# Transformer layer: token embedding, two attentions, routed mixture of experts, final feed-forward

A Trainium2 kernel in raw Bass, and a series of changes to it. Each change is traced through the code, then its result is given.

The kernel handles 32 sequences of 96 tokens as 16 pairs, and each compute engine runs a software pipeline of turns in which `at(n, k, stage)` works on pair `n - k`. Hand-written semaphores order the engines; counts such as `ya_ev`, `t_ev` and the three `big` counts say when a PSUM bank has been read and may be used again. SP loads the weights, writes zeros over `rows_dram` in 16 fills of two stores each, and stores the residual rows of each pair to `x_dram`. GPSIMD scatters each token's row into its two experts' parts of `rows_dram`, behind the fills that cover it. After the pairs come shared-expert stages and tiles of 128 rows, which go through expert weights held in a ring of 16 slots, and mixture and output stages end the work.

## The inputs

The reference program's inputs, by name, type and shape:

~~~text
x: int32 [32, 96]
L0_tok_emb: float32 [8000, 128]
L0_tok_Wq: float32 [128, 128]
L0_tok_bq: float32 [128]
L0_tok_Wk: float32 [128, 128]
L0_tok_bk: float32 [128]
L0_tok_Wv: float32 [128, 128]
L0_tok_bv: float32 [128]
L0_tok_attn_scale: float32 [128]
L0_tok_Wo: float32 [128, 128]
L0_tok_bo: float32 [128]
L0_tok_g1: float32 [128]
L0_tok_beta1: float32 [128]
L0_tok_W1: float32 [128, 512]
L0_tok_bf1: float32 [512]
L0_tok_W2: float32 [512, 128]
L0_tok_bf2: float32 [128]
L0_tok_g2: float32 [128]
L0_tok_beta2: float32 [128]
L0_attn_Wq: float32 [1024, 128]
L0_attn_Wk: float32 [1024, 128]
L0_attn_Wv: float32 [1024, 128]
L0_attn_Wo: float32 [128, 1024]
L0_ffn_ln1_g: float32 [128]
L0_ffn_ln1_b: float32 [128]
L0_ffn_Wr: float32 [128, 64]
L0_ffn_codebook: float32 [64, 64]
L0_ffn_W1: float32 [64, 128, 512]
L0_ffn_b1: float32 [64, 512]
L0_ffn_W2: float32 [64, 512, 128]
L0_ffn_b2: float32 [64, 128]
L0_ffn_Ws1: float32 [128, 256]
L0_ffn_bs1: float32 [256]
L0_ffn_Ws2: float32 [256, 128]
L0_ffn_bs2: float32 [128]
L0_ffn_ffln_g: float32 [128]
L0_ffn_ffln_b: float32 [128]
L0_ffn_Wf1: float32 [128, 512]
L0_ffn_bf1: float32 [512]
L0_ffn_Wf2: float32 [512, 128]
L0_ffn_bf2: float32 [128]
~~~

## The kernel

This version passes the check below. Parts that the changes do not touch are left out, as marked.

~~~python
from contextlib import ExitStack
import concourse.bass as bass
import numpy as np
from concourse import mybir
F32 = mybir.dt.float32
BF16 = mybir.dt.bfloat16
I32 = mybir.dt.int32
U32 = mybir.dt.uint32
ACT = mybir.ActivationFunctionType
ALU = mybir.AluOpType
AX = mybir.AxisListType
B, N, D = 32, 96, 128
G = 2
PAIRS = B // G
TN = G * N
T = B * N
VOCAB, DFF, H = 8000, 512, 8
FC = DFF // D
E, DR, TOPK, DSH = 64, 64, 2, 256
SC2 = DSH // D
TILE = 128
SLOTS = 16
ROWS_AHEAD = 8
BLOCK = 8
FIXED = 49
LEAST = 3
MOST = -(-((T * TOPK - E) // TILE + E - FIXED) // BLOCK)
MAXT = FIXED + MOST * BLOCK
RESULT_SEMS = 8
SINGLE = 4
ROWS4, TILES3 = 4, 3
NT = T // TILE
NB = NT // G
NBT = G * TILE
RELAY = BLOCK + 1
PAGES = E * T // TILE
FILLS = PAIRS
FILLS_AHEAD = 4
HALF = T // FILLS // 2
DC = D + 1
NO_ID = 8192
SHARED_LATE = 4
RESIDUALS = 3
ROWS_FIRST = 1
QG = 4
SPLIT = 2
QM = N // (QG * SPLIT)
CQ = 3
CPB = QM // CQ
CH = G * CPB
CW = SPLIT * QG * CQ * N
TRING = 4
EARLY = 2
VC = D + 2
EPS_TOK, EPS = 1e-6, 1e-5
SCALE = 1.0 / float(D) ** 0.5
TEMP = 0.7
SHARED = 0.25
MASKED = 2.0 ** 100
WCOLS = 2 * DFF + FC + D
ROWS = ["bo", "g2", "beta2", "bs2", "fbf2"]
FIRST, PAST = -1, PAIRS + 6
SHARED_EARLY = 3
BIG_ORDER = [
# ... lines 65 to 69 left out
T_ORDER = [
    (2, "p1_turn"), (5, "tn_turn"), (3, "xa_turn"), (0, "xs_turn"), (2, "x1_turn"),
]
YA_ORDER = [
    (3, "ffn2"), (2, "attend1"), (5, "router"), (5, "logits"), (1, "v_rows"), (5, "ranks"),
]
def known(value):
    return isinstance(value, int)
def wait(eng, sem, value):
    if value > 0:
        eng.wait_ge(sem, value)
def in_turns(body):
    for n in range(FIRST, PAST):
        body(n)
def at(n, k, stage, *which):
    if 0 <= n - k < PAIRS:
        stage(n - k, *which)
def at_end(n, k, stage, *which):
    if n - k == PAIRS - 1:
        stage(*which)
# ... lines 90 to 96 left out
BIG_USE, T_USE, YA_USE = (numbered(order) for order in (BIG_ORDER, T_ORDER, YA_ORDER))
for j in range(SHARED_EARLY, NB - SHARED_LATE):
    BIG_USE[f"shared {j}", PAIRS - 1] = len(BIG_USE)
def program(nc, io, out):
    with ExitStack() as ctx:
        def sb(name, shape, dt=F32):
            return ctx.enter_context(nc.sbuf_tensor(name, shape, dt))
        def ps(name):
            return ctx.enter_context(nc.psum_tensor(name, [128, 512], F32))
        rows_dram = nc.dram_tensor("rows_dram", ((PAGES + 1) * TILE, DC), F32).ap()
        x_dram = nc.dram_tensor("x_dram", (T, D), F32).ap()
        eo_dram = nc.dram_tensor("eo_dram", (TOPK * T, D), F32).ap()
# ... lines 109 to 244 left out
        fve = sb("fve", [128, G])
        frstd = sb("frstd", [128, G])
        b_s, b_qk, b_o, b_t, b_y = ps("b_s"), ps("b_qk"), ps("b_o"), ps("b_t"), ps("b_y")
        big = [ps("big0"), ps("big1"), ps("big2")]
        p_score = b_s[:, 0:SPLIT * N].rearrange("p (s n) -> p s n", s=SPLIT)
        p_q = b_qk[:, 0:TN]
        p_k = b_qk[:, TN:2 * TN]
        p_vp = b_y[0:N, 0:G * D].rearrange("p (g n) -> p g n", g=G)
        p_rT = b_y[0:DR, 0:TN]
        p_lg = b_y[0:N, 288:288 + G * E].rearrange("p (g e) -> p g e", g=G)
        p_att = b_y[0:N, 0:G * VC].rearrange("p (g n) -> p g n", g=G)
        p_y = b_y[0:N, 0:G * D].rearrange("p (g n) -> p g n", g=G)
        p_ranks = b_y[0:N, 320:320 + G * E]
        p_rank = p_ranks.rearrange("p (g n) -> p g n", g=G)
        p_o = b_o[0:N, 0:G * D].rearrange("p (g n) -> p g n", g=G)
        s = {n: ctx.enter_context(nc.semaphore("s_" + n)) for n in [
            "ids", "ld_a", "ld_b", "late", "consts", "gate", "pool_c", "setup_mm", "setup",
            "raw_mm", "raw_ev", "emb0", "emb1", "emb2", "xs", "kept", "xs_t", "qk", "queries", "add", "tanh", "score",
            "nmax", "exp1", "p1t", "vp", "att", "x1h", "x1_t", "x1T", "f", "y2",
            "h0_rows", "xa", "xa_t", "hg", "hv", "s2", "rs2", "pn",
            "nmax2", "halved", "t2", "o_init", "att2", "res", "tn", "tn_t", "r", "lg",
            "hot", "ohs", "cum", "oh", "rank_ps", "slot", "tid", "scat", "gap_e", "chain",
            "big0_ev", "big1_ev", "big2_ev", "t_ev", "ya_ev",
            *[f"{m}_{n}" for m in ("var", "rstd") for n in ("x1", "x2", "h0", "h1")],
            "x_st", "relaid", "gaps_t", "ysh", "cnt", "tinfo", "trow", "ttab", "zeros", "filled", "x_back", "toff",
            *[f"w{i}" for i in range(SLOTS)], *[f"{n}{r}" for n in ("h", "st") for r in range(ROWS_AHEAD)],
            "tr", "hbT", "g1", "silu", "g2", "eo",
            *[f"er{i}" for i in range(RESULT_SEMS)], "sh_ps", "sh", "ys", "fve", "frstd", "fn", "fT_ps",
            "fT", "f1", "fa", "f2", "of", "out"]}
        s_w = [s[f"w{i}"] for i in range(SLOTS)]
        s_h, s_st = ([s[f"{n}{r}"] for r in range(ROWS_AHEAD)] for n in ("h", "st"))
        s_big = [s["big0_ev"], s["big1_ev"], s["big2_ev"]]
        block = ctx.enter_context(nc.Block())
        def gate(eng, sem, value):
            eng.wait_ge(sem, value)
            eng.sem_inc(s["gate"], 1)
        def bank(p, what):
            return big[BIG_USE[what, p] % 3]
        def bank_free(p, what):
            use = BIG_USE[what, p]
            return s_big[use % 3], use // 3
        def big_read(p, what):
            use = BIG_USE[what, p]
            return s_big[use % 3], use // 3 + 1
        def shared_bank(j):
            return bank(PAIRS - 1, f"shared {j}") if j < NB - SHARED_LATE else big[j % 2]
        def blocks_less(eng, n):
            at = MAXT + n
            return eng.value_load(ttab[0:1, at:at + 1], min_val=LEAST - n, max_val=MOST - n)
        def number(t):
            return t if known(t) else t[0] * BLOCK + (FIXED + t[1])
        def of_ring(t, size):
            return (t if known(t) else FIXED + t[1]) % size
        def uses(t, size):
            if known(t):
                return t // size + 1
            r = FIXED + t[1]
            return t[0] + len(range(r % size, FIXED, size)) + 1
        def later(t, n):
            return t + n if t + n < FIXED else (0, t + n - FIXED)
        def result_sem(j):
            return j if j < SINGLE else SINGLE + (j - SINGLE) // 2
        def next_tile(t):
            if known(t):
                return t + 1 if t + 1 < FIXED else (0, 0)
            return (t[0], t[1] + 1) if t[1] + 1 < BLOCK else (t[0] + 1, 0)
        def tile_less(t, n):
            if known(t):
                return t - n
            if t[1] >= n:
                return (t[0], t[1] - n)
            return (t[0] - 1, t[1] - n + BLOCK) if not known(t[0]) or t[0] > 0 else FIXED + t[1] - n
        def load_rows(eng, t):
            r = of_ring(t, ROWS_AHEAD)
            page = eng.value_load(ttab[0:1, bass.ds(number(t) + (MAXT + 2), 1)], min_val=0, max_val=PAGES)
            eng.dma_start(hrow[r], rows_dram.rearrange("(t p) c -> t p c", p=TILE)[bass.ds(page, 1), :, :]
                         .rearrange("a p c -> (a p) c")).then_inc(s_h[r], 16)
        def of_pair(t, p):
            return t[:, bass.ds(p * G * TOPK, G * TOPK)]
        def pair_of(t, p):
            return t[0:N, bass.ds(p, 1), :, :].rearrange("p a g d -> p (a g) d")
        @block.sync
        def _(sp):
            def load(dst, src, sem):
                sp.dma_start(dst, src).then_inc(sem, 16)
            load(tok_i[:, :], io["x"], s["ids"])
            load(ident[:, :], io["ident"], s["ld_a"])
            load(pe_rows[:, :], io["pe"], s["ld_a"])
            load(wqk[:, 0, :], io["L0_tok_Wq"], s["ld_a"])
            load(wqk[:, 1, :], io["L0_tok_Wk"], s["ld_a"])
            load(cols[:, :], io["cols"], s["ld_a"])
            sp.wait_ge(s["emb0"], 16 * G)
            load(wvT[:, :], io["tok_WvT"], s["ld_b"])
            load(wo[:, :], io["L0_tok_Wo"], s["ld_b"])
            for n in ROWS:
                load(rows[n][:, :], io["row_" + n].partition_broadcast(128), s["ld_b"])
            for i, n in enumerate(["Wq", "Wk", "Wv", "WoT"]):
                load(raw[:, i, :].rearrange("p (h d) -> p h d", h=H),
                     io["attn_" + n].rearrange("(h k) d -> k h d", h=H), s["late"])
            load(w1[:, :], io["L0_tok_W1"], s["late"])
            load(w2[:, :, :], io["L0_tok_W2"].rearrange("(c p) n -> p c n", p=D), s["late"])
            load(mask[:, :], io["mask"], s["late"])
            load(wr[:, :], io["L0_ffn_Wr"], s["late"])
            load(cbT[:, :], io["cbT"], s["late"])
            load(tri[:, :], io["tri"], s["late"])
            load(shift_eye[:, :], io["shift_eye"], s["late"])
            load(ws1[:, :], io["L0_ffn_Ws1"], s["late"])
            load(ws2[:, :, :], io["L0_ffn_Ws2"].rearrange("(c p) n -> p c n", p=D), s["late"])
            load(wf1[:, :], io["L0_ffn_Wf1"], s["late"])
            load(wf2[:, :, :], io["L0_ffn_Wf2"].rearrange("(c p) n -> p c n", p=D), s["late"])
            sp.wait_ge(s["zeros"], 1)
            def fill(f, before=None):
                if before is not None:
                    gate(sp, s["filled"], before)
                parts = rows_dram[0:PAGES * TILE, :].rearrange("(e q r) c -> q e (r c)", e=E, r=HALF)
                for h in range(2):
                    sp.dma_start(
                        parts[bass.ds(f * 2 + h, 1), :, :].rearrange("q e (a n) -> (q e) a n", a=FILLS),
                        zeros[h * E:(h + 1) * E, 0:HALF * DC // FILLS].unsqueeze(1)
                        .to_broadcast([E, FILLS, HALF * DC // FILLS])).then_inc(s["filled"], 16)
            def store_x(p):
                gate(sp, s["res"], p + 1)
                sp.dma_start(x_dram[bass.ds(p * TN, TN), :].rearrange("(g n) d -> n g d", g=G),
                             pair_of(res, p)).then_inc(s["x_st"], 16)
            sp.wait_ge(s["ya_ev"], YA_USE["attend1", 0] + 1)
            sp.dma_start(rows_dram[PAGES * TILE:, :], zeros[:, 0:DC]).then_inc(s["filled"], 16)
            for f in range(FILLS_AHEAD):
                fill(f, 32 * f + 16)
            store_x(0)
            with sp.Fori(1, FILLS - FILLS_AHEAD + 1) as p:
                store_x(p)
                fill(p + (FILLS_AHEAD - 1), 32 * (p + (FILLS_AHEAD - 1)) + 16)
            with sp.Fori(FILLS - FILLS_AHEAD + 1, PAIRS) as p:
                store_x(p)
            sp.wait_ge(s["ttab"], 1)
            def load_expert(t):
                slot = of_ring(t, SLOTS)
                e = sp.value_load(ttab[0:1, bass.ds(number(t), 1)], min_val=0, max_val=E - 1)
                sp.dma_start(wslot[:, slot, :], io["wpack"][bass.ds(e, 1), :, :]).then_inc(s_w[slot], 16)
            def next_expert(t):
                if known(t):
                    sp.wait_ge(s["eo"], t + 1)
                else:
                    gate(sp, s["eo"], number(t) + 1)
                load_expert(later(t, SLOTS) if known(t) else (t[0] + 1, t[1]))
            for t in range(ROWS_FIRST):
                load_expert(t)
            sp.wait_ge(s["scat"], 16 * TOPK * B)
            load_rows(sp, 0)
            for t in range(1, ROWS_AHEAD):
                load_rows(sp, t)
                load_expert(t + ROWS_FIRST - 1)
            for t in range(ROWS_AHEAD + ROWS_FIRST - 1, SLOTS):
                load_expert(t)
            for t in range(FIXED):
                if t == BLOCK:
                    sp.wait_ge(s["x_st"], 16 * PAIRS)
                    load(xr.rearrange("p j (g d) -> p (j g) d", g=G), x_dram.rearrange("(q r) d -> r q d", r=TILE),
                         s["x_back"])
# ... lines 404 to 411 left out
            def load_results(first, past):
                load(er[:, first:past, :, :].rearrange("p a (g k) d -> p (a g) (k d)", k=TOPK),
                     eo_dram.rearrange("(q r k) d -> r q (k d)", r=TILE, k=TOPK)[:, first * G:past * G, :],
                     s[f"er{result_sem(first)}"])
# ... lines 416 to 419 left out
            def store_out(p):
                gate(sp, s["of"], p + 1)
                sp.dma_start(out.rearrange("b n d -> (b n) d")[bass.ds(p * NBT, NBT), :]
                             .rearrange("(g r) d -> r g d", g=G), of[:, :, :]).then_inc(s["out"], 16)
            store_out(0)
            with sp.Fori(1, NB) as p:
                store_out(p)
            sp.wait_ge(s["out"], 16 * NB)
        @block.gpsimd
        def _(pool):
# ... lines 430 to 433 left out
            def gather_rows(dst, index, sem):
                pool.indirect_dma_start(
                    dst, None, io["L0_tok_emb"], bass.IndirectOffsetOnAxis(ap=index.bitcast(U32), axis=0),
                    bounds_check=VOCAB - 1, oob_is_err=False).then_inc(sem, 16)
# ... lines 438 to 450 left out
            pool.iota(iota_t[:, :], [[1, 1]], base=0, channel_multiplier=1,
                      allow_small_or_imprecise_dtypes=True).then_inc(s["pool_c"], 1)
            pool.memset(zeros, 0.0).then_inc(s["zeros"], 1)
            def setup(p):
                if p:
                    return
                pool.wait_ge(s["late"], 16 * 15)
                pool.tensor_copy(ident_h[:, :], ident[0:N, 0:N])
                pool.tensor_copy(mask_h[:, :], mask[:, :]).then_inc(s["halved"], 1)
            def keep_x(p):
                if p == 0:
                    pool.wait_ge(s["setup"], 1)
                pool.wait_ge(s["xs"], p + 1)
                pool.tensor_tensor(pair_of(res, p), xs[:, :, :], v_bias[:, :].unsqueeze(1).to_broadcast([N, G, D]),
                                   ALU.add).then_inc(s["kept"], 1)
            def gather_emb(p, g):
                if p < EARLY:
                    return
                if g == 0:
                    wait(pool, s["xs"], p if p > EARLY else 0)
                b = p * G + g
                gather_rows(emb[:, g, :], eidx[:, b:b + 1], s["emb2"])
            def root(p, n):
                pool.wait_ge(s["var_" + n], p + 1)
                pool.tensor_tensor(rstd[n][:, :], ve[n][:, :], halves[:, 0:G], ALU.pow)\
                    .then_inc(s["rstd_" + n], 1)
            def roots_h1(p):
                pool.wait_ge(s["var_h1"], p + 1)
                pool.tensor_tensor(rstd_h[:, :], ve_h[:, :], halves[:, :], ALU.pow).then_inc(s["rstd_h1"], 1)
            def normalise(p, k):
                pool.wait_ge(s["rs2"], 4 * p + k + 1)
                v = pr[:, 4 * k:4 * k + 4, :]
                pool.tensor_tensor(v, v, rs2[:, 4 * k:4 * k + 4].unsqueeze(2).to_broadcast([N, 4, N]),
                                   ALU.mult).then_inc(s["pn"], 1)
            def residual(p):
                pool.wait_ge(s["tn"], p + 1)
                for g in range(G):
                    last = pool.tensor_scalar(pair_of(res, p)[:, g, :], tn[:, g, :], grow[:, g:g + 1],
                                              mv["h1"][:, g, 0:1], ALU.mult, ALU.add)
                last.then_inc(s["res"], 1)
            def cum_pair(p):
                pool.wait_ge(s["rank_ps"], p + 1)
                pool.tensor_tensor(cums[:, 0, :], cums[:, 1, :], ohs[:, 1, :], ALU.add).then_inc(s["cum"], 1)
            def both_hot(p):
                wait(pool, s["cum"], p)
                pool.wait_ge(s["hot"], p + 1)
                pool.tensor_tensor(ohs[:, :, :], oh[:, :, 0, :], oh[:, :, 1, :], ALU.add).then_inc(s["ohs"], 1)
            def counted(p):
                pool.wait_ge(s["ohs"], p + 1)
                pool.tensor_tensor(cums[:, 1, :], cums[:, 0, :], ohs[:, 0, :], ALU.add).then_inc(s["oh"], 1)
            def keep_rows(p):
                wait(pool, s["scat"], p * 16 * G * TOPK)
                pool.wait_ge(s["tn"], p + 1)
                pool.tensor_copy(rows_now[:, :, 0:D].rearrange("p (g k) d -> p g k d", g=G),
                                 tn[:, :, :].unsqueeze(2).to_broadcast([N, G, TOPK, D]))
                pool.tensor_copy(rows_now[:, :, D], of_pair(choice, p)).then_inc(s["tid"], 1)
            def scatter_rows(p, g):
                if g == 0:
                    pool.wait_ge(s["tid"], p + 1)
                    pool.wait_ge(s["filled"], 32 * p + 48)
                    pool.wait_ge(s["slot"], p + 1)
                for k in range(TOPK):
                    j = g * TOPK + k
                    at_col = p * G * TOPK + j
                    pool.indirect_dma_start(
                        rows_dram, bass.IndirectOffsetOnAxis(ap=slots[:, at_col:at_col + 1].bitcast(U32), axis=0),
                        rows_now[:, j, :], None, bounds_check=E * T - 1,
                        oob_is_err=False).then_inc(s["scat"], 16)
            def body(n):
                at(n, 0, keep_x)
                at(n, -1, gather_emb, 0)
                at(n, 4, normalise, 3)
                at(n, 2, root, "x1")
                at(n, 5, both_hot)
                at(n, 5, counted)
                at(n, -1, gather_emb, 1)
                at(n, 5, keep_rows)
                at(n, 3, normalise, 0)
                at(n, 4, roots_h1)
                at(n, 5, scatter_rows, 0)
                at(n, 5, cum_pair)
                at(n, 4, residual)
                at(n, 2, setup)
                at(n, 2, root, "x2")
# ... lines 535 to 539 left out
            def store_rows(t):
# ... lines 541 to 545 left out
                pool.indirect_dma_start(
                    eo_dram, bass.IndirectOffsetOnAxis(ap=toff[:, r:r + 1].bitcast(U32), axis=0),
                    eo[r], None, bounds_check=TOPK * T - 1, oob_is_err=False).then_inc(s_st[r], 16)
            def weigh():
                pool.wait_ge(s["gaps_t"], 1)
                pool.tensor_tensor(gap_e[:, :], base_e[:, :], gaps_t[:, :], ALU.pow).then_inc(s["gap_e"], 1)
            for t in range(FIXED):
                store_rows(t)
# ... lines 554 to 559 left out
            def rstd_last(j):
                pool.wait_ge(s["fve"], j + 1)
                pool.tensor_tensor(frstd[:, :], fve[:, :], fhalf[:, :], ALU.pow).then_inc(s["frstd"], 1)
# ... lines 563 to 565 left out
        def _(act):
            act.preload_act_table(ACT.Exp)
            def tanh(p, c):
                act.wait_ge(s["add"], p * CH + c + 1)
                v = ring[c % TRING]
                act.activation(v, v, ACT.Tanh).then_inc(s["tanh"], 1)
            def xT_copy(p):
                wait(act, s["qk"], p)
                wait(act, s["vp"], p)
                act.wait_ge(s["xs_t"], p + 1)
                act.activation(xT[:, :], b_t[:, 0:TN], ACT.Identity).then_inc(s["t_ev"], 1)
            def exp1(p):
                wait(act, s["p1t"], p)
                act.wait_ge(s["nmax"], p + 1)
                for x in range(SPLIT):
                    last = act.activation(p1[:, x, :], p_score[:, x, :], ACT.Exp, bias=nmax[:, x:x + 1])
                last.then_inc(s["exp1"], 1)
            def x1T_affine(p):
                wait(act, s["y2"], p)
                act.wait_ge(s["x1_t"], p + 1)
                act.activation(x1T[:, :], b_t[:, 0:TN], ACT.Identity, bias=beta1, scale=g1).then_inc(s["x1T"], 1)
                act.activation(x1bT[:, :], b_t[:, 0:TN], ACT.Identity, bias=b1f2[:, :], scale=g1)\
                    .then_inc(s["t_ev"], 1)
# ... lines 589 to 596 left out
            def products(p):
                if p:
                    return
                for i in range(4):
                    act.wait_ge(s["raw_mm"], i + 1)
                    act.activation((mh if i < 2 else vo)[:, (i % 2) * 512:(i % 2 + 1) * 512],
                                   [big[0], big[1], big[2], b_o][i][:, :], ACT.Identity,
                                   scale=-SCALE if i < 2 else 1.0).then_inc(s["raw_ev"], 1)
            def xaT_copy(p):
                wait(act, s["hv"], 4 * p)
                wait(act, s["s2"], 4 * p)
                act.wait_ge(s["xa_t"], p + 1)
                act.activation(xaT[:, :], b_t[:, 0:TN], ACT.Identity).then_inc(s["t_ev"], 1)
            def g_copy(p, k):
                wait(act, s["s2"], 4 * p - 1 + k // 2)
                act.wait_ge(s["hg"], 4 * p + k + 1)
                act.activation(gT[:, 2 * k:2 * k + 2, :].rearrange("p a n -> p (a n)"),
                               bank(p, f"heads_g {k}")[:, 0:2 * TN], ACT.Identity)\
                    .then_inc(big_read(p, f"heads_g {k}")[0], 1)
            def vv_copy(p, k):
                wait(act, s["att2"], 4 * p - 3 + k)
                act.wait_ge(s["hv"], 4 * p + k + 1)
                act.activation(vv[:, k // 2, (k % 2) * 512:(k % 2 + 1) * 512],
                               bank(p, f"heads_v {k}")[0:N, :], ACT.Identity)\
                    .then_inc(big_read(p, f"heads_v {k}")[0], 1)
# ... lines 622 to 625 left out
                    h = 4 * k + j
                    last = act.activation(pr[:, h, :], bank(p, f"scores {k}")[0:N, j * N:(j + 1) * N], ACT.Exp,
                                          bias=mx2[:, h:h + 1], scale=-1.0, accum_out=es2[:, h:h + 1])
                last.then_inc(big_read(p, f"scores {k}")[0], 1)
            def prT_copy(p, k):
                wait(act, s["att2"], 4 * p - 3 + k)
                act.wait_ge(s["t2"], 4 * p + k + 1)
                act.activation(prT[:, 4 * k:4 * k + 4, :].rearrange("p a n -> p (a n)"),
                               bank(p, f"pr_turn {k}")[0:N, 0:4 * N], ACT.Identity)\
                    .then_inc(big_read(p, f"pr_turn {k}")[0], 1)
            def hT_affine(p):
                act.wait_ge(s["tn_t"], p + 1)
                act.activation(hall[:, p, :], b_t[:, 0:TN],
                               ACT.Identity, bias=ln1_b, scale=ln1_g).then_inc(s["t_ev"], 1)
            def v_copy(p):
                wait(act, s["att"], p)
                act.wait_ge(s["vp"], p + 1)
                act.activation(vrow[:, :, 0:D], p_vp, ACT.Identity).then_inc(s["ya_ev"], 1)
            def rT_copy(p):
                wait(act, s["lg"], p)
                act.wait_ge(s["r"], p + 1)
                act.activation(rT[:, :], p_rT, ACT.Identity).then_inc(s["ya_ev"], 1)
            def silu_shared(j):
                if j == 0:
                    act.wait_ge(s["filled"], 16 + 32 * FILLS)
                    act.preload_act_table(ACT.Silu)
                if j >= 2:
                    act.wait_ge(s["ys"], j - 1)
                act.wait_ge(s["sh_ps"], j + 1)
                for c in range(SC2):
                    last = act.activation(sh[:, j % 2, c, :], shared_bank(j)[:, c * NBT:(c + 1) * NBT], ACT.Silu,
                                          bias=bs1[:, c:c + 1])
                last.then_inc(big_read(PAIRS - 1, f"shared {j}")[0] if j < NB - SHARED_LATE else s["sh"], 1)
            def body(n):
                at(n, 1, tanh, 1)
                at(n, 4, vv_copy, 1)
                at(n, 1, tanh, 2)
                at(n, 4, exp2, 1)
                at(n, 4, vv_copy, 2)
                at(n, 1, tanh, 3)
                at(n, 5, hT_affine)
                at(n, 4, exp2, 2)
                at(n, 4, vv_copy, 3)
                at(n, 5, rT_copy)
                at(n, 4, exp2, 3)
                at(n, 3, xaT_copy)
                at(n, 4, prT_copy, 0)
                at(n, 4, prT_copy, 1)
                at(n, 1, tanh, 4)
# ... lines 675 to 697 left out
            def next_rows(t):
                if known(t):
                    act.wait_ge(s["toff"], t + 1)
                else:
                    gate(act, s["toff"], number(t) + 1)
                load_rows(act, later(t, ROWS_AHEAD) if known(t) else (t[0] + 1, t[1]))
# ... lines 704 to 726 left out
            def silu_last(j):
                for c in range(FC):
                    if c % 2 == 0:
                        act.wait_ge(s["f1"], 2 * j + c // 2 + 1)
                    act.activation(fh[:, c, :], big[c // 2][:, (c % 2) * NBT:(c % 2 + 1) * NBT],
                                   ACT.Silu, bias=fbf1[:, c:c + 1]).then_inc(s["fa"], 1)
            def f_affine(j):
                act.wait_ge(s["fT_ps"], j + 1)
                act.activation(fT[:, :], b_o[:, 0:NBT], ACT.Identity, bias=ffln_b, scale=ffln_g)\
                    .then_inc(s["fT"], 1)
            def step(j):
                silu_last(j - 1)
                f_affine(j)
# ... lines 740 to 745 left out
        def _(dve):
            class Chain:
                def __init__(self):
                    self.count, self.marks = 0, {}
                def link(self, ins):
                    self.count += 1
                    ins.then_inc(s["chain"], 1)
                def wait(self):
                    dve.wait_ge(s["chain"], self.count)
                def mark(self, name):
                    self.marks[name] = self.count
                def wait_for(self, name):
                    dve.wait_ge(s["chain"], self.marks[name])
# ... lines 759 to 773 left out
            def queries(p):
                wait(dve, s["add"], p * CH)
                dve.wait_ge(s["qk"], p + 1)
                dve.tensor_scalar(qT[:, :], p_q, bqk[:, :], None, ALU.add).then_inc(s["queries"], 1)
            def add(p, c):
                if c == 0:
# ... lines 780 to 809 left out
            def softmax1_max(p):
                dve.wait_ge(s["score"], CH * (p + 1))
                dve.tensor_reduce(nmax[:, :], p_score, AX.X, ALU.max, negate=True).then_inc(s["nmax"], 1)
# ... lines 813 to 818 left out
            def stats(n, x):
                for g in range(G):
                    last = dve.bn_stats(stat[n][:, g, :], x[:, g, :])
                ch.link(last)
                ch.mark("stat_" + n)
            def means(p, n):
                if n == "h1":
                    wait(dve, s["res"], p)
                ch.wait_for("stat_" + n)
                for g in range(G):
# ... lines 829 to 842 left out
            def x1_sums(p):
                dve.wait_ge(s["att"], p + 1)
                ch.link(dve.reciprocal(rsum[:, :], p_att[:, :, D]))
                ch.mark("rsum")
            def x1_rows(p):
                dve.wait_ge(s["kept"], p + 1)
                ch.wait_for("rsum")
                for g in range(G):
                    last = dve.scalar_tensor_tensor(x1[:, g, :], p_att[:, g, 0:D], rsum[:, g:g + 1],
                                                    pair_of(res, p)[:, g, :], ALU.mult, ALU.add)
                last.then_inc(s["ya_ev"], 1)
            def x1_stats(p):
                dve.wait_ge(s["ya_ev"], YA_USE["attend1", p] + 1)
                stats("x1", x1)
            def x1_norm(p):
# ... lines 858 to 863 left out
            def x2_stats(p):
                dve.wait_ge(s["y2"], p + 1)
                stats("x2", p_y)
            def x2_rows(p):
                ch.wait_for("mv_x2")
                for g in range(G):
                    last = dve.scalar_tensor_tensor(xg[:, g, :], p_y[:, g, :], mv["x2"][:, g, 0:1],
                                                    row["g2"][:, :], ALU.subtract, ALU.mult)
                last.then_inc(s["ya_ev"], 1)
            def x2_norm(p):
                wait(dve, s["o_init"], p)
                dve.wait_ge(s["ya_ev"], YA_USE["ffn2", p] + 1)
                dve.wait_ge(s["rstd_x2"], p + 1)
                for g in range(G):
# ... lines 878 to 880 left out
            def h0_stats(p):
                dve.wait_ge(s["h0_rows"], p + 1)
                stats("h0", h0)
# ... lines 884 to 890 left out
            def mask_max(p, k):
                dve.wait_ge(s["s2"], 4 * p + k + 1)
                dve.tensor_reduce(mx2[:, 4 * k:4 * k + 4],
                                  bank(p, f"scores {k}")[0:N, 0:4 * N].rearrange("p (a n) -> p a n", a=4),
                                  AX.X, ALU.min).then_inc(s["nmax2"], 1)
            def inv_sums(p, k):
                dve.wait_ge(*big_read(p, f"scores {k}"))
                dve.reciprocal(rs2[:, 4 * k:4 * k + 4], es2[:, 4 * k:4 * k + 4]).then_inc(s["rs2"], 1)
            def h1_stats(p):
                dve.wait_ge(s["att2"], 4 * p + 4)
                stats("h1", p_o)
# ... lines 902 to 910 left out
            def route(p):
# ... lines 912 to 916 left out
                for g in range(G):
                    last = dve.max_index(topi[:, g, :], top[:, g, :], p_lg[:, g, :])
                last.then_inc(s["ya_ev"], 1)
                dve.tensor_tensor(gaps[:, p * G:(p + 1) * G], top[:, :, 1], top[:, :, 0], ALU.subtract)
            def chosen(p):
                dve.wait_ge(s["ya_ev"], YA_USE["logits", p] + 1)
                ch.link(dve.tensor_copy(of_pair(topf, p).rearrange("p (g k) -> p g k", g=G), topi[:, :, 0:TOPK]))
                ch.mark("topf")
# ... lines 925 to 931 left out
            def ranks(p):
                dve.wait_ge(s["rank_ps"], p + 1)
                for g in range(G):
                    for k in range(TOPK):
                        j = g * TOPK + k
                        last = dve.tensor_tensor_reduce(rjunk[:, j, :], p_rank[:, g, :], oh[:, g, k, :], 1.0, 0.0,
                                                        ALU.mult, ALU.add, rank[:, j:j + 1])
                last.then_inc(s["ya_ev"], 1)
                dve.wait_ge(s["ya_ev"], YA_USE["ranks", p] + 1)
                ch.link(dve.scalar_tensor_tensor(of_pair(slotf, p), of_pair(topf, p), float(T), rank[:, :],
                                                 ALU.mult, ALU.add))
                ch.wait()
                dve.tensor_scalar(of_pair(slots, p), of_pair(slotf, p), 1.0, None, ALU.mult).then_inc(s["slot"], 1)
            def shared_rows(j):
                dve.wait_ge(s["ys"], j + 1)
                dve.scalar_tensor_tensor(ysh[:, j, :].rearrange("p (g d) -> p g d", g=G),
                                         [b_s, b_qk][j % 2][:, 0:NBT].rearrange("p (g d) -> p g d", g=G), SHARED,
                                         bs2q[:, :].unsqueeze(1).to_broadcast([128, G, D]), ALU.mult, ALU.add)\
                    .then_inc(s["ysh"], 1)
            def body(n):
                at(n, 4, mask_max, 2)
# ... lines 953 to 997 left out
            in_turns(body)
            dve.wait_ge(s["cnt"], 1)
            ch.link(dve.tensor_scalar(cnti[:, :], b_t[0:MAXT, 0:E], float(TILE - 1), None, ALU.add))
            ch.wait()
# ... lines 1002 to 1033 left out
            for n in range(2):
                last = dve.tensor_scalar(tinfo[:, 1 + n:2 + n], tcol[:, 6:7], float(LEAST), float(n),
                                         ALU.max, ALU.subtract)
            last.then_inc(s["tinfo"], 1)
            dve.wait_ge(s["trow"], 1)
            dve.tensor_copy(ttab[0:1, :], b_y[0:1, 0:2 * MAXT + 2]).then_inc(s["ttab"], 1)
            dve.wait_ge(s["ttab"], 1)
            for j in range(2, NB - SHARED_LATE):
                shared_rows(j)
            def hb_affine(t):
# ... lines 1044 to 1049 left out
                dve.tensor_scalar(toff[:, r:r + 1], hrow[r][:, D:DC], float(NO_ID), None, ALU.add)\
                    .then_inc(s["toff"], 1)
            def eo_copy(t):
                dve.wait_ge(s["g2"], number(t) + 1)
                r = of_ring(t, ROWS_AHEAD)
                dve.tensor_tensor(eo[r], [b_s, b_qk][of_ring(t, 2)][:, 0:D],
                                  wslot[:, of_ring(t, SLOTS), 2 * DFF + FC:], ALU.add).then_inc(s["eo"], 1)
            def take_relaid():
                dve.wait_ge(s["relaid"], 1)
                dve.tensor_copy(gaps_t[:, :].rearrange("p (m a) -> p a m", a=TILES3),
                                b_y[:, NT * TOPK:NT * (TOPK + 1)].rearrange("p (a m) -> p a m", a=TILES3))\
                    .then_inc(s["gaps_t"], 1)
            def weights(i):
                if i == 0:
# ... lines 1064 to 1071 left out
            def add_fbf2(i):
                if i == 0:
                    dve.wait_ge(s["x_back"], 16)
                for j in range(3 * i, 3 * i + 3):
                    v = xr[:, j, :].rearrange("p (g d) -> p g d", g=G)
                    dve.tensor_tensor(v, v, rows["fbf2"][:, :].unsqueeze(1).to_broadcast([128, G, D]), ALU.add)
# ... lines 1078 to 1100 left out
            def mixture(j):
# ... lines 1102 to 1115 left out
                ch.wait()
                dve.tensor_scalar(fve[:, :], fmv[:, :, 1], EPS, None, ALU.add).then_inc(s["fve"], 1)
                ch.link(dve.tensor_tensor(rh[j % RESIDUALS], hm[:, :, :], xr[:, j, :].rearrange("p (g d) -> p g d", g=G),
                                          ALU.add))
# ... lines 1120 to 1144 left out
        def _(pe):
# ... lines 1146 to 1173 left out
            def qk(p):
                wait(pe, s["add"], p * CH)
                pe.wait_ge(s["t_ev"], T_USE["xs_turn", p] + 1)
                pe.matmul(p_k, wqk[:, 1, :], xT[:, :], start=True, stop=True)
                pe.matmul(p_q, wqk[:, 0, :], xT[:, :], start=True, stop=True).then_inc(s["qk"], 1)
# ... lines 1179 to 1186 left out
            def v_rows(p):
                if p == 0:
                    pe.wait_ge(s["setup"], 1)
                wait(pe, s["ya_ev"], YA_USE["v_rows", p])
                pe.wait_ge(s["t_ev"], T_USE["xs_turn", p] + 1)
                for g in range(G):
                    last = pe.matmul(p_vp[:, g, :], xT[:, g * N:(g + 1) * N], wvo[:, :], start=True, stop=True)
                last.then_inc(s["vp"], 1)
            def products(p):
                if p:
                    return
                pe.wait_ge(s["setup"], 1)
                pe.wait_ge(s["late"], 16 * 15)
                for i in range(4):
                    half = [big[0], big[1], big[2], b_o][i]
# ... lines 1202 to 1207 left out
            def p1_turn(p):
# ... lines 1209 to 1212 left out
                last.then_inc(s["p1t"], 1)
            def attend1(p):
                wait(pe, s["ya_ev"], YA_USE["attend1", p])
                pe.wait_ge(s["ya_ev"], YA_USE["v_rows", p] + 1)
                pe.wait_ge(s["t_ev"], T_USE["p1_turn", p] + 1)
                for g in range(G):
# ... lines 1219 to 1234 left out
            def ffn2(p):
                wait(pe, s["ya_ev"], YA_USE["ffn2", p])
                pe.wait_ge(s["t_ev"], T_USE["x1_turn", p] + 1)
                pe.wait_ge(*big_read(p, "ffn1 0"))
# ... lines 1239 to 1283 left out
            def o_begin(p):
                wait(pe, s["tn"], p)
                pe.wait_ge(s["h0_rows"], p + 1)
                pe.matmul(b_o[0:N, 0:G * D], ident[0:N, 0:N], h0[:, :, :].rearrange("p g d -> p (g d)"),
                          start=True, stop=False).then_inc(s["o_init"], 1)
# ... lines 1289 to 1302 left out
            def router(p):
                wait(pe, s["ya_ev"], YA_USE["router", p])
                pe.wait_ge(s["t_ev"], T_USE["tn_turn", p] + 1)
                pe.matmul(p_rT, wr[:, :], hall[:, p, :], start=True, stop=True).then_inc(s["r"], 1)
            def logits(p):
                wait(pe, s["ya_ev"], YA_USE["logits", p])
                pe.wait_ge(s["ya_ev"], YA_USE["router", p] + 1)
                for g in range(G):
                    last = pe.matmul(p_lg[:, g, :], rT[:, g * N:(g + 1) * N], cbT[:, :], start=True, stop=True)
                last.then_inc(s["lg"], 1)
            def ranks(p):
                wait(pe, s["ya_ev"], YA_USE["ranks", p])
                pe.wait_ge(s["oh"], p + 1)
                pe.matmul(p_ranks, tri[:, :], ohs[:, :, :].rearrange("p g e -> p (g e)"), start=True, stop=False)
# ... lines 1317 to 1319 left out
            def shared1(j):
                if j < NB - SHARED_LATE:
                    pe.wait_ge(*bank_free(PAIRS - 1, f"shared {j}"))
                elif j >= NB - SHARED_LATE + 2:
                    pe.wait_ge(s["sh"], j - 1 - (NB - SHARED_LATE))
# ... lines 1325 to 1328 left out
            def shared2(j):
                if j == 0:
                    pe.wait_ge(s["exp1"], PAIRS)
                elif j == 1:
                    pe.wait_ge(s["add"], CH * PAIRS)
                else:
                    pe.wait_ge(s["ysh"], j - 1)
                if j < NB - SHARED_LATE:
                    pe.wait_ge(*big_read(PAIRS - 1, f"shared {j}"))
                else:
                    pe.wait_ge(s["sh"], j + 1 - (NB - SHARED_LATE))
# ... lines 1340 to 1397 left out
            shared1(3)
            pe.wait_ge(s["cum"], PAIRS)
            pe.wait_ge(s["slot"], PAIRS)
            pe.matmul(b_t[0:MAXT, 0:E], ones[:, 0:MAXT], cum, start=True, stop=True).then_inc(s["cnt"], 1)
            shared2(2)
            shared1(4)
            shared2(3)
            pe.wait_ge(s["tinfo"], 1)
            for c, at_col in ((0, 0), (3, MAXT + 2)):
                pe.matmul(b_y[0:1, at_col:at_col + MAXT], tinfo[:, c:c + 1], ident[0:MAXT, 0:MAXT],
                          start=True, stop=True)
            for i in range(2):
                last = pe.matmul(b_y[0:1, MAXT + i:MAXT + i + 1], tinfo[:, 1 + i:2 + i],
                                 ident[0:MAXT, 0:1], start=True, stop=True)
            last.then_inc(s["trow"], 1)
            for j in range(5, NB - SHARED_LATE):
                shared1(j)
                shared2(j - 1)
            shared2(NB - SHARED_LATE - 1)
            def relay():
                pe.wait_ge(s["slot"], PAIRS)
                apart = gaps[:, :].rearrange("p (m b) -> p m b", b=ROWS4)
                m = NT // TILES3
                for a in range(TILES3):
                    for b in (a, a + 1):
                        eye = shift_eye[:, N + a * TILE - b * N:N + a * TILE - b * N + TILE]
                        last = pe.matmul(b_y[:, NT * TOPK + a * m:NT * TOPK + (a + 1) * m], eye, apart[:, :, b],
                                         start=(b == a), stop=(b > a))
                last.then_inc(s["relaid"], 1)
            def tile_turn(t):
                if not known(t) or t > 0:
# ... lines 1429 to 1459 left out
            for j in range(NB - SHARED_LATE - 3, NB - SHARED_LATE):
                pe.wait_ge(*big_read(PAIRS - 1, f"shared {j}"))
            pe.wait_ge(s["ysh"], NB - SHARED_LATE)
            for t in range(FIXED):
                expert1(t)
# ... lines 1465 to 1476 left out
            def f_turn(j):
                pe.wait_ge(s["fn"], j + 1)
                for g in range(G):
                    last = pe.transpose(b_o[:, g * TILE:(g + 1) * TILE], fn[:, g, :], ident[:, :])
                last.then_inc(s["fT_ps"], 1)
# ... lines 1482 to 1490 left out
            def last2(j):
                if known(j) and j == 0:
                    pe.wait_ge(s["ysh"], NB)
                else:
                    pe.wait_ge(s["of"], j)
# ... lines 1496 to 1509 left out
            def step(j):
                last1(j - 1)
                f_turn(j)
                last2(j - 1)
# ... lines 1514 to 1553 left out
def kernel(**inputs):
# ... lines 1555 to 1558 left out
    io = {n: nc.dram_tensor("in_" + n, a.shape, mybir.dt.from_np(a.dtype), kind="ExternalInput").ap()
          for n, a in arrays.items()}
    out = nc.dram_tensor("out", (B, N, D), F32, kind="ExternalOutput").ap()
# ... lines 1562 to 1565 left out
~~~

## The check

Each version is built for the chip and then run in the instruction-level simulator with its race detector on. The run must end, and the outputs must be finite and agree with the reference within bounds. A version can fail by a data race (a PSUM bank conflict among them), a semaphore race, a deadlock, NaN or inf, wrong values, a read of memory that it has not written, or a refusal by the build. The simulator fills memory that was never written with NaN and refuses most reads of bytes that still belong to an earlier tile.

## Change 1, to the kernel above

~~~diff
--- before.py
+++ after.py
@@ -266,7 +266,7 @@
             "hot", "ohs", "cum", "oh", "rank_ps", "slot", "tid", "scat", "gap_e", "chain",
             "big0_ev", "big1_ev", "big2_ev", "t_ev", "ya_ev",
             *[f"{m}_{n}" for m in ("var", "rstd") for n in ("x1", "x2", "h0", "h1")],
-            "x_st", "relaid", "gaps_t", "ysh", "cnt", "tinfo", "trow", "ttab", "zeros", "filled", "x_back", "toff",
+            "x_st", "relaid", "gaps_t", "ysh", "cnt", "tinfo", "trow", "ttab", "zeros", "filled", "filled1", "x_back", "toff",
             *[f"w{i}" for i in range(SLOTS)], *[f"{n}{r}" for n in ("h", "st") for r in range(ROWS_AHEAD)],
             "tr", "hbT", "g1", "silu", "g2", "eo",
             *[f"er{i}" for i in range(RESULT_SEMS)], "sh_ps", "sh", "ys", "fve", "frstd", "fn", "fT_ps",
@@ -291,6 +291,8 @@
         def blocks_less(eng, n):
             at = MAXT + n
             return eng.value_load(ttab[0:1, at:at + 1], min_val=LEAST - n, max_val=MOST - n)
+        def fill_done(f):
+            return (s["filled1"], 32 * (f // 2 + 1)) if f % 2 else (s["filled"], 16 + 32 * (f // 2 + 1))
         def number(t):
             return t if known(t) else t[0] * BLOCK + (FIXED + t[1])
         def of_ring(t, size):
@@ -353,28 +355,30 @@
             load(wf1[:, :], io["L0_ffn_Wf1"], s["late"])
             load(wf2[:, :, :], io["L0_ffn_Wf2"].rearrange("(c p) n -> p c n", p=D), s["late"])
             sp.wait_ge(s["zeros"], 1)
-            def fill(f, before=None):
-                if before is not None:
-                    gate(sp, s["filled"], before)
+            def fill(f):
+                if f == 1:
+                    sp.wait_ge(s["filled"], 16)
+                elif f >= 2:
+                    sp.wait_ge(*fill_done(f - 2))
                 parts = rows_dram[0:PAGES * TILE, :].rearrange("(e q r) c -> q e (r c)", e=E, r=HALF)
                 for h in range(2):
                     sp.dma_start(
                         parts[bass.ds(f * 2 + h, 1), :, :].rearrange("q e (a n) -> (q e) a n", a=FILLS),
                         zeros[h * E:(h + 1) * E, 0:HALF * DC // FILLS].unsqueeze(1)
-                        .to_broadcast([E, FILLS, HALF * DC // FILLS])).then_inc(s["filled"], 16)
+                        .to_broadcast([E, FILLS, HALF * DC // FILLS])).then_inc(fill_done(f)[0], 16)
             def store_x(p):
-                gate(sp, s["res"], p + 1)
+                sp.wait_ge(s["res"], p + 1)
                 sp.dma_start(x_dram[bass.ds(p * TN, TN), :].rearrange("(g n) d -> n g d", g=G),
                              pair_of(res, p)).then_inc(s["x_st"], 16)
-            sp.wait_ge(s["ya_ev"], YA_USE["attend1", 0] + 1)
+            sp.wait_ge(s["late"], 16 * 15)
             sp.dma_start(rows_dram[PAGES * TILE:, :], zeros[:, 0:DC]).then_inc(s["filled"], 16)
             for f in range(FILLS_AHEAD):
-                fill(f, 32 * f + 16)
+                fill(f)
             store_x(0)
-            with sp.Fori(1, FILLS - FILLS_AHEAD + 1) as p:
+            for p in range(1, FILLS - FILLS_AHEAD + 1):
                 store_x(p)
-                fill(p + (FILLS_AHEAD - 1), 32 * (p + (FILLS_AHEAD - 1)) + 16)
-            with sp.Fori(FILLS - FILLS_AHEAD + 1, PAIRS) as p:
+                fill(p + (FILLS_AHEAD - 1))
+            for p in range(FILLS - FILLS_AHEAD + 1, PAIRS):
                 store_x(p)
             sp.wait_ge(s["ttab"], 1)
             def load_expert(t):
@@ -507,7 +511,9 @@
             def scatter_rows(p, g):
                 if g == 0:
                     pool.wait_ge(s["tid"], p + 1)
-                    pool.wait_ge(s["filled"], 32 * p + 48)
+                    if p:
+                        pool.wait_ge(*fill_done(p - 1))
+                    pool.wait_ge(*fill_done(p))
                     pool.wait_ge(s["slot"], p + 1)
                 for k in range(TOPK):
                     j = g * TOPK + k
@@ -647,7 +653,8 @@
                 act.activation(rT[:, :], p_rT, ACT.Identity).then_inc(s["ya_ev"], 1)
             def silu_shared(j):
                 if j == 0:
-                    act.wait_ge(s["filled"], 16 + 32 * FILLS)
+                    act.wait_ge(*fill_done(FILLS - 2))
+                    act.wait_ge(*fill_done(FILLS - 1))
                     act.preload_act_table(ACT.Silu)
                 if j >= 2:
                     act.wait_ge(s["ys"], j - 1)
~~~

The change splits the fill counts between `filled` and a new `filled1`, unrolls the sync engine's fill loops, starts them after `late`, and lets `fill(0)` issue without a wait while `fill(1)` waits for 16 on `filled`. Two things are to be checked: whether `filled` at 16 in `fill(1)` can come only from the trailing-page store, and whether the `fill_done` waits in `scatter_rows` cover every fill up to `p`.

The trailing-page store adds 16 to `filled`. `fill(0)` follows with neither branch of its `if` taken, and its two stores count on `filled` as well, since `fill_done(0)[0]` is that semaphore. Three stores worth 48 are therefore in flight when `fill(1)` waits for 16. The Trainium skill's page "DMA: Bandwidth & Descriptors" says that the engines of a DMA finish independently and that transfers sharing one semaphore fill each other's count. The 16 can come from the trailing page, from either half of `fill(0)` or from a mixture, so the wait is a semaphore race.

In `scatter_rows`, 48 on `filled` is the sum of all three stores, and `fill(2)` waits for it before adding more. `fill(3)` waits likewise for 32 on `filled1`. Each `fill_done` value is thus a full total, and those of `p - 1` and `p` cover fills 0 to `p`.

On a chip the early pass would harm no byte: `fill(1)` reads only `zeros`, writes other rows and counts on `filled1`. The wait breaks the race detector's rule all the same.

Verdict: it fails with a semaphore race.

Result: the version failed with a semaphore race.

~~~text
SemaphoreRace: SP (I-87) waits for semaphore $182 s_filled >= 16, which can be met by SP (I-83) (incremented it to 16) and also by SP (I-85) (incremented it to 48): on hardware the wait may pass after either.
~~~

## Change 2, to the kernel above

~~~diff
--- before.py
+++ after.py
@@ -266,7 +266,7 @@
             "hot", "ohs", "cum", "oh", "rank_ps", "slot", "tid", "scat", "gap_e", "chain",
             "big0_ev", "big1_ev", "big2_ev", "t_ev", "ya_ev",
             *[f"{m}_{n}" for m in ("var", "rstd") for n in ("x1", "x2", "h0", "h1")],
-            "x_st", "relaid", "gaps_t", "ysh", "cnt", "tinfo", "trow", "ttab", "zeros", "filled", "x_back", "toff",
+            "x_st", "relaid", "gaps_t", "ysh", "cnt", "tinfo", "trow", "ttab", "zeros", "filled", "filled1", "x_back", "toff",
             *[f"w{i}" for i in range(SLOTS)], *[f"{n}{r}" for n in ("h", "st") for r in range(ROWS_AHEAD)],
             "tr", "hbT", "g1", "silu", "g2", "eo",
             *[f"er{i}" for i in range(RESULT_SEMS)], "sh_ps", "sh", "ys", "fve", "frstd", "fn", "fT_ps",
@@ -291,6 +291,8 @@
         def blocks_less(eng, n):
             at = MAXT + n
             return eng.value_load(ttab[0:1, at:at + 1], min_val=LEAST - n, max_val=MOST - n)
+        def fill_done(f):
+            return (s["filled1"], 32 * (f // 2 + 1)) if f % 2 else (s["filled"], 16 + 32 * (f // 2 + 1))
         def number(t):
             return t if known(t) else t[0] * BLOCK + (FIXED + t[1])
         def of_ring(t, size):
@@ -353,28 +355,30 @@
             load(wf1[:, :], io["L0_ffn_Wf1"], s["late"])
             load(wf2[:, :, :], io["L0_ffn_Wf2"].rearrange("(c p) n -> p c n", p=D), s["late"])
             sp.wait_ge(s["zeros"], 1)
-            def fill(f, before=None):
-                if before is not None:
-                    gate(sp, s["filled"], before)
+            def fill(f):
+                if f == 0:
+                    sp.wait_ge(s["filled"], 16)
+                elif f >= 2:
+                    sp.wait_ge(*fill_done(f - 2))
                 parts = rows_dram[0:PAGES * TILE, :].rearrange("(e q r) c -> q e (r c)", e=E, r=HALF)
                 for h in range(2):
                     sp.dma_start(
                         parts[bass.ds(f * 2 + h, 1), :, :].rearrange("q e (a n) -> (q e) a n", a=FILLS),
                         zeros[h * E:(h + 1) * E, 0:HALF * DC // FILLS].unsqueeze(1)
-                        .to_broadcast([E, FILLS, HALF * DC // FILLS])).then_inc(s["filled"], 16)
+                        .to_broadcast([E, FILLS, HALF * DC // FILLS])).then_inc(fill_done(f)[0], 16)
             def store_x(p):
-                gate(sp, s["res"], p + 1)
+                sp.wait_ge(s["res"], p + 1)
                 sp.dma_start(x_dram[bass.ds(p * TN, TN), :].rearrange("(g n) d -> n g d", g=G),
                              pair_of(res, p)).then_inc(s["x_st"], 16)
-            sp.wait_ge(s["ya_ev"], YA_USE["attend1", 0] + 1)
+            sp.wait_ge(s["late"], 16 * 15)
             sp.dma_start(rows_dram[PAGES * TILE:, :], zeros[:, 0:DC]).then_inc(s["filled"], 16)
             for f in range(FILLS_AHEAD):
-                fill(f, 32 * f + 16)
+                fill(f)
             store_x(0)
-            with sp.Fori(1, FILLS - FILLS_AHEAD + 1) as p:
+            for p in range(1, FILLS - FILLS_AHEAD + 1):
                 store_x(p)
-                fill(p + (FILLS_AHEAD - 1), 32 * (p + (FILLS_AHEAD - 1)) + 16)
-            with sp.Fori(FILLS - FILLS_AHEAD + 1, PAIRS) as p:
+                fill(p + (FILLS_AHEAD - 1))
+            for p in range(FILLS - FILLS_AHEAD + 1, PAIRS):
                 store_x(p)
             sp.wait_ge(s["ttab"], 1)
             def load_expert(t):
@@ -507,7 +511,9 @@
             def scatter_rows(p, g):
                 if g == 0:
                     pool.wait_ge(s["tid"], p + 1)
-                    pool.wait_ge(s["filled"], 32 * p + 48)
+                    if p:
+                        pool.wait_ge(*fill_done(p - 1))
+                    pool.wait_ge(*fill_done(p))
                     pool.wait_ge(s["slot"], p + 1)
                 for k in range(TOPK):
                     j = g * TOPK + k
@@ -647,7 +653,8 @@
                 act.activation(rT[:, :], p_rT, ACT.Identity).then_inc(s["ya_ev"], 1)
             def silu_shared(j):
                 if j == 0:
-                    act.wait_ge(s["filled"], 16 + 32 * FILLS)
+                    act.wait_ge(*fill_done(FILLS - 2))
+                    act.wait_ge(*fill_done(FILLS - 1))
                     act.preload_act_table(ACT.Silu)
                 if j >= 2:
                     act.wait_ge(s["ys"], j - 1)
~~~

The change alternates fills between `filled` and a new `filled1`, makes `fill(0)` wait for the trailing-page store and later fills for the one two before, unrolls the loops, and starts after `late`. Two things are to be checked: whether each value waited for on `filled` and `filled1` stands for one fixed set of completed stores, and whether the two waits in `scatter_rows` cover every fill up to `p`.

`filled` can hold only the trailing page's 16 when `fill(0)` waits for 16. `fill(0)` brings it to 48, and `fill(2)` waits for `fill_done(0)`, 16 + 32 = 48, before adding its own 32. On `filled1`, `fill(1)` counts from zero to 32, and `fill(3)` waits for that 32. Every later fill waits for the full total of the one two before it. After the trailing page, which is alone on `filled`, only the two halves of one fill are ever in flight on a semaphore, and each value waited for after the 16 marks the end of a fill.

At pair 0, 48 covers the trailing page and `fill(0)`. From pair 1 on, `fill_done(p - 1)` and `fill_done(p)` take one semaphore each and close all even and all odd fills up to `p`. `silu_shared` waits for 16 + 8 * 32 = 272 and 8 * 32 = 256, both full sums.

The waits can be met. From `fill(4)` on, `fill(p)` follows `store_x(p - 3)`, which needs `residual(p - 3)`, issued in GPSIMD's turn `p + 1`; `scatter_rows(p, 0)` comes in turn `p + 5`. `late` receives 15 loads of 16, the value waited for.

Verdict: it passes the check.

Result: the version passed the check.

## Change 3, to the kernel above

~~~diff
--- before.py
+++ after.py
@@ -369,12 +369,12 @@
             sp.wait_ge(s["ya_ev"], YA_USE["attend1", 0] + 1)
             sp.dma_start(rows_dram[PAGES * TILE:, :], zeros[:, 0:DC]).then_inc(s["filled"], 16)
             for f in range(FILLS_AHEAD):
-                fill(f, 32 * f + 16)
+                fill(f)
             store_x(0)
-            with sp.Fori(1, FILLS - FILLS_AHEAD + 1) as p:
+            for p in range(1, FILLS - FILLS_AHEAD + 1):
                 store_x(p)
-                fill(p + (FILLS_AHEAD - 1), 32 * (p + (FILLS_AHEAD - 1)) + 16)
-            with sp.Fori(FILLS - FILLS_AHEAD + 1, PAIRS) as p:
+                fill(p + (FILLS_AHEAD - 1))
+            for p in range(FILLS - FILLS_AHEAD + 1, PAIRS):
                 store_x(p)
             sp.wait_ge(s["ttab"], 1)
             def load_expert(t):
~~~

The change calls `fill` without its `before` value, so fills no longer wait on `filled`, and turns the two sync-engine loops over pairs into unrolled Python loops. Two things are to be checked: whether `filled` at `32 * p + 48` in `scatter_rows` implies that fills 0 to `p` have all landed, and whether the `gate` wait in `store_x` still orders each store after its `res` rows.

With `before` left at `None`, `fill` runs no `gate`. SP issues the trailing page and fills 0 to 3 one after another: nine stores, 144 on `filled`, with no wait between them. `scatter_rows(0, 0)` waits for `32 * p + 48` = 48, three stores' worth. By the Trainium skill's page "DMA: Bandwidth & Descriptors", a later DMA's increments may arrive before an earlier DMA's data has landed. The 48 can be the trailing page with both halves of `fill(0)`, or a half of `fill(2)` with both halves of `fill(3)`. That is a semaphore race at GPSIMD's first wait on `filled`. It is a real danger too: `fill(0)` zeroes the first 192 rows of each expert's part, and a late zero can wipe a scattered row.

`store_x` keeps `gate(sp, s["res"], p + 1)`. `residual` raises `res` once per pair on its last instruction, and the unrolled ranges 1 to 12 and 13 to 15 visit each remaining pair once after `store_x(0)`. That order holds, and it does not show which fills have landed.

Verdict: it fails with a semaphore race.

Result: the version failed with a semaphore race.

~~~text
SemaphoreRace: Pool (I-1520) waits for semaphore $182 s_filled >= 48, which can be met by SP (I-83) (incremented it to 16), SP (I-84) (incremented it to 32), SP (I-85) (incremented it to 48) and also by SP (I-89) (incremented it to 112), SP (I-90) (incremented it to 128), SP (I-91) (incremented it to 144): on hardware the wait may pass after either.
~~~

## Change 4, on top of change 2

~~~diff
--- before.py
+++ after.py
@@ -355,11 +355,9 @@
             load(wf1[:, :], io["L0_ffn_Wf1"], s["late"])
             load(wf2[:, :, :], io["L0_ffn_Wf2"].rearrange("(c p) n -> p c n", p=D), s["late"])
             sp.wait_ge(s["zeros"], 1)
-            def fill(f):
-                if f == 0:
-                    sp.wait_ge(s["filled"], 16)
-                elif f >= 2:
-                    sp.wait_ge(*fill_done(f - 2))
+            def fill(f, before=None):
+                if before is not None:
+                    gate(sp, s["filled"], before)
                 parts = rows_dram[0:PAGES * TILE, :].rearrange("(e q r) c -> q e (r c)", e=E, r=HALF)
                 for h in range(2):
                     sp.dma_start(
~~~

The change gives `fill` back its optional `before` argument in place of its built-in waits, while the callers still pass only `f`. Two things are to be checked: whether the stores in flight together on `filled` or on `filled1` leave each `fill_done` value tied to one particular fill, and whether the waits in `silu_shared` still stand for the end of all fills.

The callers pass only `f`, so `before` is `None` and `fill` waits for nothing. SP sends the trailing page and fills 0 to 3 back to back. `fill_done(f)[0]` puts `fill(0)` and `fill(2)` on `filled` beside the trailing page, 16 + 32 + 32 = 80 in flight, and fills 1 and 3 on `filled1`, 64 in flight. `scatter_rows(0, 0)` skips the `if p:` wait and waits for `fill_done(0)`, 48 on `filled`. The Trainium skill's page "DMA: Bandwidth & Descriptors" warns that completions of a later DMA fill the count of an earlier one on a shared semaphore. The 48 can be the trailing page with all of `fill(0)`, or one half of `fill(0)` with all of `fill(2)`: a semaphore race. On a chip a late half of `fill(0)` could zero rows already scattered. Pair 1's 32 on `filled1` has the same fault, but pair 0's wait comes first in GPSIMD's program.

`silu_shared` waits for 16 + 8 * 32 = 272 on `filled` and 8 * 32 = 256 on `filled1`. Those are the sums of every store issued on each, so that end still holds.

Verdict: it fails with a semaphore race.

Result: the version failed with a semaphore race.

~~~text
SemaphoreRace: Pool (I-1504) waits for semaphore $182 s_filled >= 48, which can be met by SP (I-83) (incremented it to 16), SP (I-84) (incremented it to 32), SP (I-85) (incremented it to 48) and also by SP (I-85) (incremented it to 48), SP (I-88) (incremented it to 64), SP (I-89) (incremented it to 80): on hardware the wait may pass after either.
~~~

## Change 5, on top of change 2

~~~diff
--- before.py
+++ after.py
@@ -370,7 +370,7 @@
                 sp.wait_ge(s["res"], p + 1)
                 sp.dma_start(x_dram[bass.ds(p * TN, TN), :].rearrange("(g n) d -> n g d", g=G),
                              pair_of(res, p)).then_inc(s["x_st"], 16)
-            sp.wait_ge(s["late"], 16 * 15)
+            sp.wait_ge(s["ya_ev"], YA_USE["attend1", 0] + 1)
             sp.dma_start(rows_dram[PAGES * TILE:, :], zeros[:, 0:DC]).then_inc(s["filled"], 16)
             for f in range(FILLS_AHEAD):
                 fill(f)
~~~

The change makes the sync engine wait for the first `attend1` read on `ya_ev`, instead of for `late`, before it stores the trailing page and begins the fills. Two things are to be checked: whether `ya_ev` reaches that value without any work that itself waits for `filled` or `filled1`, and whether nothing later on the sync engine depends on its dropped wait for `late`.

`x1_rows(0)` on VectorE reads `p_att` and raises `ya_ev` to the value in question, the one `x1_stats(0)` waits for. TensorE begins each use of `b_y` in `YA_ORDER` with a wait for that use's own count, so `ya_ev` climbs one use at a time. `x1_rows(0)` needs `att` from `attend1(0)` and `kept` from `keep_x(0)`, which GPSIMD runs in turn 0. Outside SP, the fills are waited for in `scatter_rows`, first called in turn 5, and in `silu_shared(0)`, which reads a bank of pair `PAIRS - 1`. Neither stands before pair 0's first attention, and SP has issued every load through `wf2` by then, so the value arrives.

For `late`, `setup` on GPSIMD and `products` on TensorE hold their own waits for 16 * 15. Between the new wait and `store_x(0)`, SP issues only the trailing page and fills 0 to 3, which read `zeros`, behind `sp.wait_ge(s["zeros"], 1)`, and write `rows_dram`. `store_x(0)` waits for `residual(0)` of GPSIMD's turn 4, and GPSIMD passes `late` in `setup` in turn 2. All later SP work is therefore behind `late` as well.

Verdict: it passes the check.

Result: the version passed the check.
